# DLRM tower: one-hot lookups moved to split float32r tables and overlapped with the previous tile, double-buffered gathers, unrolled tile loop

A Trainium2 kernel in raw Bass, reviewed for correctness before it was run.

## The reference

~~~python
import numpy as np
import jax
import jax.numpy as jnp
def _softmax(x, axis=-1):
    return jax.nn.softmax(x, axis=axis)
def _gelu(x):
    return jax.nn.gelu(x, approximate=True)
def _silu(x):
    return jax.nn.silu(x)
def _sigmoid(x):
    return jax.nn.sigmoid(x)
def _layernorm(x, axis=-1, eps=1e-05):
    m = jnp.mean(x, axis=axis, keepdims=True)
    v = jnp.var(x, axis=axis, keepdims=True)
    return (x - m) / jnp.sqrt(v + eps)
def _scatter_add(tgt, idx, src, axis=0):
    return tgt.at[idx].add(src)
def _segment_sum(src, seg, n):
    return jax.ops.segment_sum(src, seg, n)
kernel_name = 'mk_dlrm_tower_d1_rec_r8_bd556e'
def setup_inputs(seed: int=0):
    np.random.seed(seed)
    _w = jnp.asarray
    def _rec_inputs():
        import jax
        import jax.numpy as jnp
        _tk = jax.random.key(seed)
        ids = jnp.stack([jax.random.randint(jax.random.fold_in(_tk, 200 + f), (512,), 0, v, jnp.int32) for f, v in enumerate([1250, 1000, 1250, 125000, 12500, 12500, 12500, 1250, 1000, 1000, 1000, 1250, 12500, 12500, 12500, 12500, 1250, 12500, 1000, 1000, 1000, 1250, 1000, 1250, 1250, 1000])], axis=1)
        tbl_0 = 0.05 * jax.random.normal(jax.random.fold_in(_tk, 500 + 0), (1250, 128), jnp.float32)
        tbl_1 = 0.05 * jax.random.normal(jax.random.fold_in(_tk, 500 + 1), (1000, 128), jnp.float32)
        tbl_2 = 0.05 * jax.random.normal(jax.random.fold_in(_tk, 500 + 2), (1250, 128), jnp.float32)
        tbl_3 = 0.05 * jax.random.normal(jax.random.fold_in(_tk, 500 + 3), (125000, 128), jnp.float32)
        tbl_4 = 0.05 * jax.random.normal(jax.random.fold_in(_tk, 500 + 4), (12500, 128), jnp.float32)
        tbl_5 = 0.05 * jax.random.normal(jax.random.fold_in(_tk, 500 + 5), (12500, 128), jnp.float32)
        tbl_6 = 0.05 * jax.random.normal(jax.random.fold_in(_tk, 500 + 6), (12500, 128), jnp.float32)
        tbl_7 = 0.05 * jax.random.normal(jax.random.fold_in(_tk, 500 + 7), (1250, 128), jnp.float32)
        tbl_8 = 0.05 * jax.random.normal(jax.random.fold_in(_tk, 500 + 8), (1000, 128), jnp.float32)
        tbl_9 = 0.05 * jax.random.normal(jax.random.fold_in(_tk, 500 + 9), (1000, 128), jnp.float32)
        tbl_10 = 0.05 * jax.random.normal(jax.random.fold_in(_tk, 500 + 10), (1000, 128), jnp.float32)
        tbl_11 = 0.05 * jax.random.normal(jax.random.fold_in(_tk, 500 + 11), (1250, 128), jnp.float32)
        tbl_12 = 0.05 * jax.random.normal(jax.random.fold_in(_tk, 500 + 12), (12500, 128), jnp.float32)
        tbl_13 = 0.05 * jax.random.normal(jax.random.fold_in(_tk, 500 + 13), (12500, 128), jnp.float32)
        tbl_14 = 0.05 * jax.random.normal(jax.random.fold_in(_tk, 500 + 14), (12500, 128), jnp.float32)
        tbl_15 = 0.05 * jax.random.normal(jax.random.fold_in(_tk, 500 + 15), (12500, 128), jnp.float32)
        tbl_16 = 0.05 * jax.random.normal(jax.random.fold_in(_tk, 500 + 16), (1250, 128), jnp.float32)
        tbl_17 = 0.05 * jax.random.normal(jax.random.fold_in(_tk, 500 + 17), (12500, 128), jnp.float32)
        tbl_18 = 0.05 * jax.random.normal(jax.random.fold_in(_tk, 500 + 18), (1000, 128), jnp.float32)
        tbl_19 = 0.05 * jax.random.normal(jax.random.fold_in(_tk, 500 + 19), (1000, 128), jnp.float32)
        tbl_20 = 0.05 * jax.random.normal(jax.random.fold_in(_tk, 500 + 20), (1000, 128), jnp.float32)
        tbl_21 = 0.05 * jax.random.normal(jax.random.fold_in(_tk, 500 + 21), (1250, 128), jnp.float32)
        tbl_22 = 0.05 * jax.random.normal(jax.random.fold_in(_tk, 500 + 22), (1000, 128), jnp.float32)
        tbl_23 = 0.05 * jax.random.normal(jax.random.fold_in(_tk, 500 + 23), (1250, 128), jnp.float32)
        tbl_24 = 0.05 * jax.random.normal(jax.random.fold_in(_tk, 500 + 24), (1250, 128), jnp.float32)
        tbl_25 = 0.05 * jax.random.normal(jax.random.fold_in(_tk, 500 + 25), (1000, 128), jnp.float32)
        _rk = jax.random.fold_in(_tk, 7)
        r_dense_x = -0.000514642 + 1.00011 * jax.random.normal(jax.random.fold_in(_rk, 101), (512, 128), jnp.float32)
        W_top1 = 0.0456912 * jax.random.normal(jax.random.fold_in(_tk, 801), (479, 512), jnp.float32)
        W_top2 = 0.0441942 * jax.random.normal(jax.random.fold_in(_tk, 802), (512, 256), jnp.float32)
        W_top3 = 0.0625 * jax.random.normal(jax.random.fold_in(_tk, 803), (256, 1), jnp.float32)
        b_top1 = jnp.zeros((512,), jnp.float32)
        b_top2 = jnp.zeros((256,), jnp.float32)
        return (r_dense_x, ids, tbl_0, tbl_1, tbl_2, tbl_3, tbl_4, tbl_5, tbl_6, tbl_7, tbl_8, tbl_9, tbl_10, tbl_11, tbl_12, tbl_13, tbl_14, tbl_15, tbl_16, tbl_17, tbl_18, tbl_19, tbl_20, tbl_21, tbl_22, tbl_23, tbl_24, tbl_25, W_top1, b_top1, W_top2, b_top2, W_top3)
    r_dense_x, ids, tbl_0, tbl_1, tbl_2, tbl_3, tbl_4, tbl_5, tbl_6, tbl_7, tbl_8, tbl_9, tbl_10, tbl_11, tbl_12, tbl_13, tbl_14, tbl_15, tbl_16, tbl_17, tbl_18, tbl_19, tbl_20, tbl_21, tbl_22, tbl_23, tbl_24, tbl_25, W_top1, b_top1, W_top2, b_top2, W_top3 = _rec_inputs()
    def _L0_rec_setup():
        import jax, jax.numpy as jnp
        import numpy as np
        F = 26
        D = 128
        B = 2048
        _TRIU_I, _TRIU_J = np.triu_indices(F + 1, k=1)
        _TRIU_I = jnp.asarray(_TRIU_I)
        _TRIU_J = jnp.asarray(_TRIU_J)
        key = jax.random.key(seed)
        k1, k2 = jax.random.split(key)
        sparse_x = jax.random.normal(k1, (B, F, D), dtype=jnp.float32)
        dense_x = jax.random.normal(k2, (B, D), dtype=jnp.float32)
        return {'sparse_x': sparse_x, 'dense_x': dense_x}
    _L0_rec_all = _L0_rec_setup()
    _L0_rec_in = {k: v for k, v in _L0_rec_all.items() if k in ()}
    del _L0_rec_all
    return {'r_dense_x': r_dense_x, 'ids': ids, 'tbl_0': tbl_0, 'tbl_1': tbl_1, 'tbl_2': tbl_2, 'tbl_3': tbl_3, 'tbl_4': tbl_4, 'tbl_5': tbl_5, 'tbl_6': tbl_6, 'tbl_7': tbl_7, 'tbl_8': tbl_8, 'tbl_9': tbl_9, 'tbl_10': tbl_10, 'tbl_11': tbl_11, 'tbl_12': tbl_12, 'tbl_13': tbl_13, 'tbl_14': tbl_14, 'tbl_15': tbl_15, 'tbl_16': tbl_16, 'tbl_17': tbl_17, 'tbl_18': tbl_18, 'tbl_19': tbl_19, 'tbl_20': tbl_20, 'tbl_21': tbl_21, 'tbl_22': tbl_22, 'tbl_23': tbl_23, 'tbl_24': tbl_24, 'tbl_25': tbl_25, 'W_top1': W_top1, 'b_top1': b_top1, 'W_top2': W_top2, 'b_top2': b_top2, 'W_top3': W_top3}
def reference(r_dense_x, ids, tbl_0, tbl_1, tbl_2, tbl_3, tbl_4, tbl_5, tbl_6, tbl_7, tbl_8, tbl_9, tbl_10, tbl_11, tbl_12, tbl_13, tbl_14, tbl_15, tbl_16, tbl_17, tbl_18, tbl_19, tbl_20, tbl_21, tbl_22, tbl_23, tbl_24, tbl_25, W_top1, b_top1, W_top2, b_top2, W_top3):
    import jax
    import jax.numpy as jnp
    def _L0_rec_ref(sparse_x, dense_x):
        import jax, jax.numpy as jnp
        import numpy as np
        F = 26
        D = 128
        B = 2048
        _TRIU_I, _TRIU_J = np.triu_indices(F + 1, k=1)
        _TRIU_I = jnp.asarray(_TRIU_I)
        _TRIU_J = jnp.asarray(_TRIU_J)
        combined = jnp.concatenate([sparse_x, dense_x[:, None, :]], axis=1)
        interact = jnp.einsum('bfd,bgd->bfg', combined, combined)
        return interact[:, _TRIU_I, _TRIU_J]
    e = jnp.stack([tbl_0[ids[:, 0]], tbl_1[ids[:, 1]], tbl_2[ids[:, 2]], tbl_3[ids[:, 3]], tbl_4[ids[:, 4]], tbl_5[ids[:, 5]], tbl_6[ids[:, 6]], tbl_7[ids[:, 7]], tbl_8[ids[:, 8]], tbl_9[ids[:, 9]], tbl_10[ids[:, 10]], tbl_11[ids[:, 11]], tbl_12[ids[:, 12]], tbl_13[ids[:, 13]], tbl_14[ids[:, 14]], tbl_15[ids[:, 15]], tbl_16[ids[:, 16]], tbl_17[ids[:, 17]], tbl_18[ids[:, 18]], tbl_19[ids[:, 19]], tbl_20[ids[:, 20]], tbl_21[ids[:, 21]], tbl_22[ids[:, 22]], tbl_23[ids[:, 23]], tbl_24[ids[:, 24]], tbl_25[ids[:, 25]]], axis=1)
    z = _L0_rec_ref(e, r_dense_x)
    z = z.reshape(z.shape[0], -1)
    h = jnp.concatenate([z, r_dense_x], axis=1)
    h = jnp.maximum(h @ W_top1 + b_top1, 0.0)
    h = jnp.maximum(h @ W_top2 + b_top2, 0.0)
    y = h @ W_top3
    return y
_drawn_inputs = setup_inputs
def setup_inputs(seed=0):
    import zlib
    import numpy as np
    out = dict(_drawn_inputs(seed))
    spreads = {'b_top1': (0.0, 0.1), 'b_top2': (0.0, 0.1)}
    factors = {}
    for name, (base, spread) in spreads.items():
        noise = np.random.default_rng([zlib.crc32(name.encode()), seed]).standard_normal(out[name].shape)
        drawn = base * np.exp(spread * noise) if base else spread * noise
        out[name] = jnp.asarray(drawn.astype(out[name].dtype))
    for name, factor in factors.items():
        out[name] = (out[name] * factor).astype(out[name].dtype)
    return out
~~~

## The kernel before

This version passed the check below.

~~~python
from contextlib import ExitStack
import concourse.bass as bass
from concourse import mybir
F32 = mybir.dt.float32
I32 = mybir.dt.int32
ALU = mybir.AluOpType
ACT = mybir.ActivationFunctionType
P = 128
BATCH = 512
TILES = BATCH // P
FEATURES = 26
DIM = 128
SLOTS = FEATURES + 1
N1, N2 = 512, 256
C1, C2 = N1 // P, N2 // P
ONEHOT = [1, 8, 9, 10]
ROWS = 1000
RP = 125
RC = ROWS // RP
GATHERED = [f for f in range(FEATURES) if f not in ONEHOT]
SLOT_OF = ONEHOT + GATHERED + [FEATURES]
GROUP = 4
GROUPS = -(-SLOTS // GROUP)
HALF = 3
S = 4
R = P // S
FP = 32
QUADS = 4
RQ = R // QUADS
J = 4
NI = -(-SLOTS // J)
RECT = [2 * i * (i - 1) for i in range(NI + 1)]
PLACES = RECT[NI] + (J - 1) * NI
BANK = 512
def pair_places():
    for g in range(SLOTS):
        i, j = divmod(g, J)
        for f in range(g):
            place = RECT[i] + f if f < J * i else RECT[NI] + (J - 1) * i + f - J * i
            yield place, j, f, g
def dlrm_tower(nc, dense, ids, tables, w1_pairs, w1_dense, b1, w2, b2, w3, out):
    with ExitStack() as ctx:
        def sb(name, shape, dt=F32):
            return ctx.enter_context(nc.sbuf_tensor(name, shape, dt))
        def sem(name):
            return ctx.enter_context(nc.semaphore(name))
        ones = sb("ones", [P, P])
        ident = sb("ident", [P, P])
        row_id = sb("row_id", [P, RC])
        table_sb = [sb(f"table{k}", [RP, RC * DIM]) for k in range(len(ONEHOT))]
        w1p_sb = sb("w1p_sb", [PLACES, J, N1])
        w1d_sb = sb("w1d_sb", [DIM, N1])
        w2_sb = sb("w2_sb", [P, C1, N2])
        w3_sb = sb("w3_sb", [P, C2])
        b1_sb = sb("b1_sb", [P, C1])
        b2_sb = sb("b2_sb", [P, C2])
        idx = [sb(f"idx{h}", [P, FEATURES], I32) for h in range(2)]
        ids_all = sb("ids_all", [P, TILES, FEATURES], I32)
        ids_f = sb("ids_f", [P, TILES, len(ONEHOT)])
        diag = sb("diag", [P, len(ONEHOT), P])
        onehot = sb("onehot", [RP, len(ONEHOT), RC, P])
        x = sb("x", [P, SLOTS, DIM])
        xt = sb("xt", [P, P, FP])
        dense_t = sb("dense_t", [P, S, R])
        gram = sb("gram", [P, SLOTS, R])
        pairs = sb("pairs", [P, S, PLACES])
        zt = sb("zt", [PLACES, S, J, R])
        h1 = sb("h1", [P, C1, P])
        h2 = sb("h2", [P, C2, P])
        y_row = sb("y_row", [1, BATCH])
        bank_t = [ctx.enter_context(nc.psum_tensor(f"bank_t{i}", [P, BANK], F32)) for i in range(2)]
        bank_g = [ctx.enter_context(nc.psum_tensor(f"bank_g{i}", [P, 2, BANK], F32)) for i in range(2)]
        bank_m = [ctx.enter_context(nc.psum_tensor(f"bank_m{i}", [P, BANK], F32)) for i in range(2)]
        idx_loaded = [sem(f"idx_loaded{h}") for h in range(2)]
        dense_loaded = sem("dense_loaded")
        ids_loaded = sem("ids_loaded")
        tables_loaded = sem("tables_loaded")
        weights_loaded = sem("weights_loaded")
        landed = {s: sem(f"landed{s}") for s in range(len(ONEHOT), FEATURES)}
        ones_ready = sem("ones_ready")
        const_ready = sem("const_ready")
        pads_ready = sem("pads_ready")
        ids_f_ready = sem("ids_f_ready")
        diag_ready = sem("diag_ready")
        id_rows_ready = sem("id_rows_ready")
        onehot_ready = sem("onehot_ready")
        group_ready = sem("group_ready")
        xt_dve, xt_act = sem("xt_dve"), sem("xt_act")
        gram_ready = sem("gram_ready")
        gram_dve, gram_act = sem("gram_dve"), sem("gram_act")
        fold_ready = sem("fold_ready")
        pairs_dve, pairs_act = sem("pairs_dve"), sem("pairs_act")
        zt_ready = sem("zt_ready")
        zt_dve, zt_act = sem("zt_dve"), sem("zt_act")
        h1_ready = sem("h1_ready")
        h1_dve, h1_act = sem("h1_dve"), sem("h1_act")
        h2_ready = sem("h2_ready")
        h2_dve, h2_act = sem("h2_dve"), sem("h2_act")
        y_ready = sem("y_ready")
        y_done = sem("y_done")
        stored = sem("stored")
        ids_tiles = ids.rearrange("(p t) f -> p t f", t=TILES)
        dense_tiles = dense.rearrange("(p t) d -> p t d", t=TILES)
        XT_DVE = GROUPS // 2 + 2
        XT_ACT = GROUPS // 2
        def group_slots(g):
            return range(GROUP * g, min(GROUP * g + GROUP, SLOTS))
        block = ctx.enter_context(nc.Block())
        @block.sync
        def _(sp):
            sp.dma_start(idx[0][:, :], ids_tiles[:, 0, :]).then_inc(idx_loaded[0], 16)
            sp.dma_start(idx[1][:, :], ids_tiles[:, 0, :]).then_inc(idx_loaded[1], 16)
            sp.dma_start(ids_all[:, :, :], ids_tiles).then_inc(ids_loaded, 16)
            sp.dma_start(x[:, FEATURES, :], dense_tiles[:, 0, :]).then_inc(dense_loaded, 16)
            for k, f in enumerate(ONEHOT):
                sp.dma_start(table_sb[k][:, :], tables[f].rearrange("(p c) d -> p (c d)", c=RC)).then_inc(tables_loaded, 16)
            with sp.Fori(1, TILES) as t:
                sp.wait_ge(group_ready, GROUPS * t - (GROUPS - 1 - HALF))
                sp.nop(nofuse=True)
                sp.dma_start(idx[0][:, :], ids_tiles[:, bass.ds(t, 1), :]).then_inc(idx_loaded[0], 16)
                sp.wait_ge(group_ready, GROUPS * t)
                sp.nop(nofuse=True)
                sp.dma_start(idx[1][:, :], ids_tiles[:, bass.ds(t, 1), :]).then_inc(idx_loaded[1], 16)
                sp.dma_start(x[:, FEATURES, :], dense_tiles[:, bass.ds(t, 1), :]).then_inc(dense_loaded, 16)
            sp.wait_ge(y_done, TILES)
            sp.dma_start(out.rearrange("b o -> o b"), y_row[:, :]).then_inc(stored, 16)
            sp.wait_ge(stored, 16)
        @block.gpsimd
        def _(pool):
            pool.wait_ge(ones_ready, 1)
            pool.affine_select(out=ident[:, :], in_=ones[:, :], compare_op=ALU.is_equal, fill=0.0, base=0,
                               pattern=[[-1, P]], channel_multiplier=1).then_inc(const_ready, 1)
            pool.iota(row_id[:, :], [[1, RC]], base=0, channel_multiplier=RC,
                      allow_small_or_imprecise_dtypes=True).then_inc(const_ready, 1)
            with pool.Fori(0, TILES) as t:
                for h in range(2):
                    pool.wait_ge(idx_loaded[h], 16 * t + 16)
                    pool.nop(nofuse=True)
                    for g in (range(1, HALF + 1) if h == 0 else range(HALF + 1, GROUPS)):
                        for s in group_slots(g):
                            if s < FEATURES:
                                f = SLOT_OF[s]
                                pool.indirect_dma_start(
                                    x[:, s, :], None, tables[f][:, :],
                                    bass.IndirectOffsetOnAxis(ap=idx[h][:, f:f + 1], axis=0)).then_inc(landed[s], 16)
        @block.tensor
        def _(pe):
            def id_rows(t):
                pe.wait_ge(diag_ready, t + 1)
                pe.matmul(bank_t[1][:, :], ones[:, :], diag[:, :, :], start=True, stop=True).then_inc(id_rows_ready, 1)
            def look_up(t):
                for k in range(len(ONEHOT)):
                    pe.wait_ge(onehot_ready, len(ONEHOT) * t + k + 1)
                    for c in range(RC):
                        mm = pe.matmul(bank_t[0][:, k * P:(k + 1) * P], table_sb[k][:, c * DIM:(c + 1) * DIM],
                                       onehot[:, k, c, :], start=(c == 0), stop=(c == RC - 1))
                mm.then_inc(group_ready, 1)
            def turn_group(t, g):
                if g >= 3 and g % 2 == 1:
                    pe.wait_ge(xt_act, XT_ACT * t + g // 2)
                if g >= 2 and g % 2 == 0:
                    pe.wait_ge(xt_dve, XT_DVE * t + g // 2)
                for n, s in enumerate(group_slots(g)):
                    if s < FEATURES:
                        pe.wait_ge(landed[s], 16 * t + 16)
                    else:
                        pe.wait_ge(dense_loaded, 16 * t + 16)
                    mm = pe.transpose(bank_t[g % 2][:, n * P:(n + 1) * P], x[:, s, :], ident[:, :])
                mm.then_inc(group_ready, 1)
            def grams(t):
                pe.wait_ge(xt_dve, XT_DVE * t + XT_DVE)
                pe.wait_ge(xt_act, XT_ACT * t + XT_ACT)
                for q in range(QUADS):
                    if q >= 2:
                        pe.wait_ge(gram_dve, QUADS * t + q - 1)
                        pe.wait_ge(gram_act, QUADS * t + q - 1)
                    for n in range(RQ):
                        p0 = S * (q * RQ + n)
                        at = SLOTS * S * (n % GROUP)
                        mm = pe.matmul(bank_g[q % 2][:, n // GROUP, at:at + SLOTS * S], xt[:, p0:p0 + S, :],
                                       xt[:, p0:p0 + S, 0:SLOTS], start=True, stop=True)
                    mm.then_inc(gram_ready, 1)
            def fold(t):
                pe.wait_ge(gram_dve, QUADS * t + QUADS)
                pe.wait_ge(gram_act, QUADS * t + QUADS)
                for i in range(NI):
                    g0, g1 = J * i, min(J * i + J, SLOTS)
                    mm = pe.transpose(bank_g[0][0:(g1 - g0) * R, i // GROUP, (i % GROUP) * P:(i % GROUP + 1) * P],
                                      gram[:, g0:g1, :], ident[:, :])
                    if i % GROUP == GROUP - 1 or i == NI - 1:
                        mm.then_inc(fold_ready, 1)
            def turn_pairs(t):
                pe.wait_ge(pairs_dve, t + 1)
                pe.wait_ge(pairs_act, t + 1)
                for s in range(S):
                    mm = pe.transpose(bank_g[1][0:PLACES, s // 2, (s % 2) * P:(s % 2 + 1) * P],
                                      pairs[:, s, :], ident[:, :])
                    if s % 2 == 1:
                        mm.then_inc(zt_ready, 1)
            def layer_1(t):
                for n in range(C1):
                    pe.matmul(bank_m[n // 2][:, (n % 2) * P:(n % 2 + 1) * P], w1d_sb[:, n * P:(n + 1) * P],
                              dense_t[:, :, :], start=(n % 2 == 0), stop=False, skip_group_check=True)
                pe.wait_ge(zt_dve, t + 1)
                pe.wait_ge(zt_act, t + 1)
                for n in range(C1):
                    for j in range(J):
                        mm = pe.matmul(bank_m[n // 2][:, (n % 2) * P:(n % 2 + 1) * P], w1p_sb[:, j, n * P:(n + 1) * P],
                                       zt[:, :, j, :], start=False, stop=(j == J - 1), skip_group_check=True)
                    if n % 2 == 1:
                        mm.then_inc(h1_ready, 1)
            def layer_2(t):
                for n in range(C1):
                    if n == 0:
                        pe.wait_ge(h1_dve, t + 1)
                    if n == 2:
                        pe.wait_ge(h1_act, t + 1)
                    for m in range(C2):
                        mm = pe.matmul(bank_g[0][:, m, 0:P], w2_sb[:, n, m * P:(m + 1) * P], h1[:, n, :],
                                       start=(n == 0), stop=(n == C1 - 1))
                        if n == C1 - 1:
                            mm.then_inc(h2_ready, 1)
            def layer_3(t):
                pe.wait_ge(h2_dve, t + 1)
                pe.wait_ge(h2_act, t + 1)
                for m in range(C2):
                    mm = pe.matmul(bank_m[0][0:1, 0:P], w3_sb[:, m:m + 1], h2[:, m, :], start=(m == 0), stop=(m == C2 - 1))
                mm.then_inc(y_ready, 1)
            pe.wait_ge(const_ready, 2)
            pe.wait_ge(pads_ready, 2)
            pe.wait_ge(tables_loaded, 16 * len(ONEHOT))
            pe.wait_ge(weights_loaded, 16 * 6)
            with pe.Fori(0, TILES) as t:
                id_rows(t)
                look_up(t)
                for g in range(1, GROUPS):
                    turn_group(t, g)
                grams(t)
                fold(t)
                turn_pairs(t)
                layer_1(t)
                layer_2(t)
                layer_3(t)
        def move_group(eng_copy, g):
            slots = group_slots(g)
            n = len(slots)
            return eng_copy(xt[:, :, slots[0]:slots[0] + n],
                            bank_t[g % 2][:, 0:n * P].rearrange("d (s p) -> d p s", p=P))
        def move_gram(eng_copy, q, s):
            rows = slice(FP * s, FP * s + FP)
            src = bank_g[q % 2][rows, :, 0:GROUP * S * SLOTS].rearrange("f b (r s g) -> f b r s g", r=GROUP, s=S)
            dst = gram[rows, :, q * RQ:(q + 1) * RQ].rearrange("f g (b r) -> f b r g", b=2)
            return eng_copy(dst, src[:, :, :, s, :])
        def move_pairs(eng_copy, b):
            i0, i1 = GROUP * b, min(GROUP * b + GROUP, NI)
            for i in range(max(i0, 1), i1):
                np_ = (min(J * i + J, SLOTS) - J * i) * R
                src = bank_g[0][0:np_, b, (i - i0) * P:(i - i0 + 1) * P].rearrange("p (s f) -> p s f", s=S)
                eng_copy(pairs[0:np_, :, RECT[i]:RECT[i + 1]], src[:, :, 0:J * i])
            for j in range(1, J):
                n = (i1 if J * (i1 - 1) + j < SLOTS else i1 - 1) - i0
                rows = slice(R * j, R * j + R)
                src = bank_g[0][rows, b, 0:BANK].rearrange("p (i s f) -> p i s f", i=GROUP, s=S)
                dst = pairs[rows, :, RECT[NI]:].rearrange("p s (i f) -> p i s f", f=J - 1)
                for f in range(j):
                    start = J * i0 + f
                    last = eng_copy(dst[:, i0:i0 + n, :, f],
                                    diagonal(bank_g[0], rows, b, start, n))
            return last
        def diagonal(bank, rows, b, start, n):
            flat = bank[rows, b, :]
            ap = bass.AP(flat.tensor, flat.offset + start, [list(flat.ap[0]), [P + J, n], [FP, S]])
            return ap
        @block.vector
        def _(dve):
            def copy(o, i):
                return dve.tensor_copy(o, i)
            def make_onehots(t):
                dve.tensor_tensor(diag[:, :, :], ident[:, None, :].to_broadcast([P, len(ONEHOT), P]),
                                  ids_f[:, bass.ds(t, 1), :].rearrange("p a k -> p (a k)")[:, :, None].to_broadcast([P, len(ONEHOT), P]),
                                  ALU.mult).then_inc(diag_ready, 1)
                dve.wait_ge(id_rows_ready, t + 1)
                for k in range(len(ONEHOT)):
                    dve.tensor_tensor(onehot[:, k, :, :],
                                      bank_t[1][0:RP, None, k * P:(k + 1) * P].to_broadcast([RP, RC, P]),
                                      row_id[0:RP, :, None].to_broadcast([RP, RC, P]),
                                      ALU.is_equal).then_inc(onehot_ready, 1)
            dve.memset(ones[:, :], 1.0).then_inc(ones_ready, 1)
            dve.memset(xt[:, :, SLOTS:], 0.0).then_inc(pads_ready, 1)
            dve.memset(pairs[:, :, :], 0.0).then_inc(pads_ready, 1)
            dve.wait_ge(ids_loaded, 16)
            for k, f in enumerate(ONEHOT):
                dve.tensor_copy(ids_f[:, :, k:k + 1], ids_all[:, :, f:f + 1]).then_inc(ids_f_ready, 1)
            dve.wait_ge(ids_f_ready, len(ONEHOT))
            dve.wait_ge(const_ready, 2)
            dve.wait_ge(pads_ready, 2)
            dve.wait_ge(weights_loaded, 16 * 6)
            with dve.Fori(0, TILES) as t:
                make_onehots(t)
                for g in range(0, GROUPS, 2):
                    dve.wait_ge(group_ready, GROUPS * t + g + 1)
                    move_group(copy, g).then_inc(xt_dve, 1)
                n = FEATURES % GROUP
                dve.tensor_copy(dense_t[:, :, :], bank_t[0][:, n * P:(n + 1) * P].rearrange("d (r s) -> d s r", s=S)).then_inc(xt_dve, 1)
                for q in range(QUADS):
                    dve.wait_ge(gram_ready, QUADS * t + q + 1)
                    move_gram(copy, q, 0)
                    move_gram(copy, q, 1).then_inc(gram_dve, 1)
                dve.wait_ge(fold_ready, 2 * t + 1)
                move_pairs(copy, 0).then_inc(pairs_dve, 1)
                dve.wait_ge(zt_ready, 2 * t + 1)
                dve.tensor_copy(zt[:, 0:2, :, :], bank_g[1][0:PLACES, 0, 0:2 * P]).then_inc(zt_dve, 1)
                dve.wait_ge(h1_ready, 2 * t + 1)
                for n in range(2):
                    last = dve.tensor_scalar(h1[:, n, :], bank_m[0][:, n * P:(n + 1) * P], b1_sb[:, n:n + 1], 0.0,
                                             ALU.add, ALU.max)
                last.then_inc(h1_dve, 1)
                dve.wait_ge(h2_ready, 2 * t + 1)
                dve.tensor_scalar(h2[:, 0, :], bank_g[0][:, 0, 0:P], b2_sb[:, 0:1], 0.0, ALU.add, ALU.max).then_inc(h2_dve, 1)
                dve.wait_ge(y_ready, t + 1)
                dve.tensor_copy(y_row.rearrange("o (r s t) -> o t s r", s=S, t=TILES)[:, bass.ds(t, 1), :, :],
                                bank_m[0][0:1, 0:P].rearrange("o (s r) -> o s r", s=S)).then_inc(y_done, 1)
        @block.scalar
        def _(act):
            def copy(o, i):
                return act.copy(o, i)
            act.dma_start(w1p_sb[:, :, :], w1_pairs).then_inc(weights_loaded, 16)
            act.dma_start(w1d_sb[:, :], w1_dense).then_inc(weights_loaded, 16)
            act.dma_start(w2_sb[:, :, :], w2.rearrange("(c p) n -> p c n", p=P)).then_inc(weights_loaded, 16)
            act.dma_start(w3_sb[:, :], w3).then_inc(weights_loaded, 16)
            act.dma_start(b1_sb[:, :], b1).then_inc(weights_loaded, 16)
            act.dma_start(b2_sb[:, :], b2).then_inc(weights_loaded, 16)
            act.wait_ge(weights_loaded, 16 * 6)
            act.wait_ge(pads_ready, 2)
            with act.Fori(0, TILES) as t:
                for g in range(1, GROUPS, 2):
                    act.wait_ge(group_ready, GROUPS * t + g + 1)
                    move_group(copy, g).then_inc(xt_act, 1)
                for q in range(QUADS):
                    act.wait_ge(gram_ready, QUADS * t + q + 1)
                    move_gram(copy, q, 2)
                    move_gram(copy, q, 3).then_inc(gram_act, 1)
                act.wait_ge(fold_ready, 2 * t + 2)
                move_pairs(copy, 1).then_inc(pairs_act, 1)
                act.wait_ge(zt_ready, 2 * t + 2)
                act.copy(zt[:, 2:4, :, :], bank_g[1][0:PLACES, 1, 0:2 * P]).then_inc(zt_act, 1)
                act.wait_ge(h1_ready, 2 * t + 2)
                for n in range(2, 4):
                    last = act.activation(h1[:, n, :], bank_m[1][:, (n - 2) * P:(n - 1) * P], ACT.Relu, bias=b1_sb[:, n:n + 1])
                last.then_inc(h1_act, 1)
                act.wait_ge(h2_ready, 2 * t + 2)
                act.activation(h2[:, 1, :], bank_g[0][:, 1, 0:P], ACT.Relu, bias=b2_sb[:, 1:2]).then_inc(h2_act, 1)
def kernel(**inputs):
    import numpy as np
    import concourse.bacc as bacc
    from concourse.bass_utils import run_bass_kernel_spmd
    w1 = np.asarray(inputs["W_top1"])
    n_pairs = SLOTS * (SLOTS - 1) // 2
    w1_pairs = np.zeros((PLACES, J, N1), w1.dtype)
    for place, j, f, g in pair_places():
        a, b = sorted((SLOT_OF[f], SLOT_OF[g]))
        w1_pairs[place, j] = w1[a * SLOTS - a * (a + 1) // 2 + b - a - 1]
    data = {
        "dense": np.asarray(inputs["r_dense_x"]),
        "ids": np.asarray(inputs["ids"]),
        "w1_pairs": w1_pairs,
        "w1_dense": w1[n_pairs:],
        "b1": np.asarray(inputs["b_top1"]).reshape(C1, P).T,
        "w2": np.asarray(inputs["W_top2"]),
        "b2": np.asarray(inputs["b_top2"]).reshape(C2, P).T,
        "w3": np.asarray(inputs["W_top3"]).reshape(C2, P).T,
    }
    for f in range(FEATURES):
        data[f"table_{f}"] = np.asarray(inputs[f"tbl_{f}"])
    nc = bacc.Bacc("TRN2", target_bir_lowering=False, num_devices=1)
    arrays, aps = {}, {}
    for name, a in data.items():
        arrays[f"in_{name}"] = np.ascontiguousarray(a)
        aps[name] = nc.dram_tensor(f"in_{name}", a.shape, mybir.dt.from_np(a.dtype), kind="ExternalInput").ap()
    out = nc.dram_tensor("out_y", (BATCH, 1), F32, kind="ExternalOutput").ap()
    dlrm_tower(nc, aps["dense"], aps["ids"], [aps[f"table_{f}"] for f in range(FEATURES)], aps["w1_pairs"],
               aps["w1_dense"], aps["b1"], aps["w2"], aps["b2"], aps["w3"], out)
    r = run_bass_kernel_spmd(nc, [arrays], core_ids=[0])
    return r.results[0]["out_y"]
~~~

## The change

The change speeds up the tower by unrolling the four batch tiles and doing the next tile's one-hot table lookups in the gaps of the current tile's PE work. A fifth 1000-row table moves from gathering to one-hot matmul. The resident tables are split into a high and a low float32r part, so that the faster matmul dtype still reproduces the fp32 rows. All ids and dense rows are loaded once, and gathered rows go into two alternating `x` buffers so the pool queue can run ahead of the PE.

~~~diff
--- before.py
+++ after.py
@@ -2,8 +2,11 @@
 import concourse.bass as bass
 from concourse import mybir
 F32 = mybir.dt.float32
 I32 = mybir.dt.int32
+U32 = mybir.dt.uint32
+F32R = mybir.dt.float32r
+HIGH_BITS = 0xFFFFF000
 ALU = mybir.AluOpType
 ACT = mybir.ActivationFunctionType
 P = 128
 BATCH = 512
@@ -12,17 +15,17 @@
 DIM = 128
 SLOTS = FEATURES + 1
 N1, N2 = 512, 256
 C1, C2 = N1 // P, N2 // P
-ONEHOT = [1, 8, 9, 10]
+ONEHOT = [1, 8, 9, 10, 18]
 ROWS = 1000
 RP = 125
 RC = ROWS // RP
+K = len(ONEHOT)
 GATHERED = [f for f in range(FEATURES) if f not in ONEHOT]
 SLOT_OF = ONEHOT + GATHERED + [FEATURES]
 GROUP = 4
 GROUPS = -(-SLOTS // GROUP)
-HALF = 3
 S = 4
 R = P // S
 FP = 32
 QUADS = 4
@@ -44,23 +47,27 @@
             return ctx.enter_context(nc.sbuf_tensor(name, shape, dt))
         def sem(name):
             return ctx.enter_context(nc.semaphore(name))
         ones = sb("ones", [P, P])
+        ones_r = sb("ones_r", [P, P], F32R)
         ident = sb("ident", [P, P])
         row_id = sb("row_id", [P, RC])
-        table_sb = [sb(f"table{k}", [RP, RC * DIM]) for k in range(len(ONEHOT))]
+        raw = [sb(f"raw{k}", [RP, RC * DIM]) for k in range(K)]
+        upper = [sb(f"upper{i}", [RP, RC * DIM]) for i in range(2)]
+        table_hi = [sb(f"table_hi{k}", [RP, RC * DIM], F32R) for k in range(K)]
+        table_lo = [sb(f"table_lo{k}", [RP, RC * DIM], F32R) for k in range(K)]
         w1p_sb = sb("w1p_sb", [PLACES, J, N1])
         w1d_sb = sb("w1d_sb", [DIM, N1])
         w2_sb = sb("w2_sb", [P, C1, N2])
         w3_sb = sb("w3_sb", [P, C2])
         b1_sb = sb("b1_sb", [P, C1])
         b2_sb = sb("b2_sb", [P, C2])
-        idx = [sb(f"idx{h}", [P, FEATURES], I32) for h in range(2)]
-        ids_all = sb("ids_all", [P, TILES, FEATURES], I32)
-        ids_f = sb("ids_f", [P, TILES, len(ONEHOT)])
-        diag = sb("diag", [P, len(ONEHOT), P])
-        onehot = sb("onehot", [RP, len(ONEHOT), RC, P])
-        x = sb("x", [P, SLOTS, DIM])
+        ids_sb = sb("ids_sb", [P, TILES, FEATURES], I32)
+        ids_f = sb("ids_f", [P, TILES, K])
+        diag = sb("diag", [P, K, P], F32R)
+        onehot = sb("onehot", [RP, K, RC, P], F32R)
+        dense_sb = sb("dense_sb", [P, TILES, DIM])
+        x = [sb(f"x{b}", [P, FEATURES - K, DIM]) for b in range(2)]
         xt = sb("xt", [P, P, FP])
         dense_t = sb("dense_t", [P, S, R])
         gram = sb("gram", [P, SLOTS, R])
         pairs = sb("pairs", [P, S, PLACES])
@@ -70,14 +77,16 @@
         y_row = sb("y_row", [1, BATCH])
         bank_t = [ctx.enter_context(nc.psum_tensor(f"bank_t{i}", [P, BANK], F32)) for i in range(2)]
         bank_g = [ctx.enter_context(nc.psum_tensor(f"bank_g{i}", [P, 2, BANK], F32)) for i in range(2)]
         bank_m = [ctx.enter_context(nc.psum_tensor(f"bank_m{i}", [P, BANK], F32)) for i in range(2)]
-        idx_loaded = [sem(f"idx_loaded{h}") for h in range(2)]
         dense_loaded = sem("dense_loaded")
         ids_loaded = sem("ids_loaded")
-        tables_loaded = sem("tables_loaded")
+        table_loaded = [sem(f"table_loaded{k}") for k in range(K)]
+        upper_ready = sem("upper_ready")
+        hi_ready = sem("hi_ready")
+        lo_ready = sem("lo_ready")
         weights_loaded = sem("weights_loaded")
-        landed = {s: sem(f"landed{s}") for s in range(len(ONEHOT), FEATURES)}
+        landed = {s: sem(f"landed{s}") for s in range(K, FEATURES)}
         ones_ready = sem("ones_ready")
         const_ready = sem("const_ready")
         pads_ready = sem("pads_ready")
         ids_f_ready = sem("ids_f_ready")
@@ -107,22 +116,11 @@
             return range(GROUP * g, min(GROUP * g + GROUP, SLOTS))
         block = ctx.enter_context(nc.Block())
         @block.sync
         def _(sp):
-            sp.dma_start(idx[0][:, :], ids_tiles[:, 0, :]).then_inc(idx_loaded[0], 16)
-            sp.dma_start(idx[1][:, :], ids_tiles[:, 0, :]).then_inc(idx_loaded[1], 16)
-            sp.dma_start(ids_all[:, :, :], ids_tiles).then_inc(ids_loaded, 16)
-            sp.dma_start(x[:, FEATURES, :], dense_tiles[:, 0, :]).then_inc(dense_loaded, 16)
+            sp.dma_start(ids_sb[:, :, :], ids_tiles).then_inc(ids_loaded, 16)
             for k, f in enumerate(ONEHOT):
-                sp.dma_start(table_sb[k][:, :], tables[f].rearrange("(p c) d -> p (c d)", c=RC)).then_inc(tables_loaded, 16)
-            with sp.Fori(1, TILES) as t:
-                sp.wait_ge(group_ready, GROUPS * t - (GROUPS - 1 - HALF))
-                sp.nop(nofuse=True)
-                sp.dma_start(idx[0][:, :], ids_tiles[:, bass.ds(t, 1), :]).then_inc(idx_loaded[0], 16)
-                sp.wait_ge(group_ready, GROUPS * t)
-                sp.nop(nofuse=True)
-                sp.dma_start(idx[1][:, :], ids_tiles[:, bass.ds(t, 1), :]).then_inc(idx_loaded[1], 16)
-                sp.dma_start(x[:, FEATURES, :], dense_tiles[:, bass.ds(t, 1), :]).then_inc(dense_loaded, 16)
+                sp.dma_start(raw[k][:, :], tables[f].rearrange("(p c) d -> p (c d)", c=RC)).then_inc(table_loaded[k], 16)
             sp.wait_ge(y_done, TILES)
             sp.dma_start(out.rearrange("b o -> o b"), y_row[:, :]).then_inc(stored, 16)
             sp.wait_ge(stored, 16)
         @block.gpsimd
@@ -131,42 +129,54 @@
             pool.affine_select(out=ident[:, :], in_=ones[:, :], compare_op=ALU.is_equal, fill=0.0, base=0,
                                pattern=[[-1, P]], channel_multiplier=1).then_inc(const_ready, 1)
             pool.iota(row_id[:, :], [[1, RC]], base=0, channel_multiplier=RC,
                       allow_small_or_imprecise_dtypes=True).then_inc(const_ready, 1)
-            with pool.Fori(0, TILES) as t:
-                for h in range(2):
-                    pool.wait_ge(idx_loaded[h], 16 * t + 16)
-                    pool.nop(nofuse=True)
-                    for g in (range(1, HALF + 1) if h == 0 else range(HALF + 1, GROUPS)):
-                        for s in group_slots(g):
-                            if s < FEATURES:
-                                f = SLOT_OF[s]
-                                pool.indirect_dma_start(
-                                    x[:, s, :], None, tables[f][:, :],
-                                    bass.IndirectOffsetOnAxis(ap=idx[h][:, f:f + 1], axis=0)).then_inc(landed[s], 16)
+            pool.wait_ge(ids_loaded, 16)
+            for t in range(TILES):
+                for g in range(K // GROUP, GROUPS):
+                    if t >= 2:
+                        pool.wait_ge(group_ready, GROUPS * (t - 2) + g + 1)
+                    for s in group_slots(g):
+                        if K <= s < FEATURES:
+                            f = SLOT_OF[s]
+                            pool.indirect_dma_start(
+                                x[t % 2][:, s - K, :], None, tables[f][:, :],
+                                bass.IndirectOffsetOnAxis(ap=ids_sb[:, t, f:f + 1], axis=0)).then_inc(landed[s], 16)
         @block.tensor
         def _(pe):
             def id_rows(t):
                 pe.wait_ge(diag_ready, t + 1)
-                pe.matmul(bank_t[1][:, :], ones[:, :], diag[:, :, :], start=True, stop=True).then_inc(id_rows_ready, 1)
-            def look_up(t):
-                for k in range(len(ONEHOT)):
-                    pe.wait_ge(onehot_ready, len(ONEHOT) * t + k + 1)
-                    for c in range(RC):
-                        mm = pe.matmul(bank_t[0][:, k * P:(k + 1) * P], table_sb[k][:, c * DIM:(c + 1) * DIM],
-                                       onehot[:, k, c, :], start=(c == 0), stop=(c == RC - 1))
-                mm.then_inc(group_ready, 1)
+                for b, k0 in enumerate(range(0, K, GROUP)):
+                    k1 = min(k0 + GROUP, K)
+                    mm = pe.matmul(bank_m[1 - b][:, 0:(k1 - k0) * P], ones_r[:, :], diag[:, k0:k1, :], start=True, stop=True)
+                mm.then_inc(id_rows_ready, 1)
+            def look_up(t, k):
+                if t == 0:
+                    pe.wait_ge(hi_ready, k + 1)
+                    pe.wait_ge(lo_ready, k + 1)
+                pe.wait_ge(onehot_ready, K * t + k + 1)
+                for c in range(RC):
+                    for part, table in enumerate((table_hi, table_lo)):
+                        mm = pe.matmul(bank_t[k // GROUP % 2][:, k % GROUP * P:(k % GROUP + 1) * P],
+                                       table[k][:, c * DIM:(c + 1) * DIM], onehot[:, k, c, :],
+                                       start=(c == 0 and part == 0), stop=(c == RC - 1 and part == 1))
+                if k % GROUP == GROUP - 1:
+                    mm.then_inc(group_ready, 1)
             def turn_group(t, g):
                 if g >= 3 and g % 2 == 1:
                     pe.wait_ge(xt_act, XT_ACT * t + g // 2)
                 if g >= 2 and g % 2 == 0:
                     pe.wait_ge(xt_dve, XT_DVE * t + g // 2)
                 for n, s in enumerate(group_slots(g)):
+                    if s < K:
+                        continue
                     if s < FEATURES:
                         pe.wait_ge(landed[s], 16 * t + 16)
+                        rows = x[t % 2][:, s - K, :]
                     else:
-                        pe.wait_ge(dense_loaded, 16 * t + 16)
-                    mm = pe.transpose(bank_t[g % 2][:, n * P:(n + 1) * P], x[:, s, :], ident[:, :])
+                        pe.wait_ge(dense_loaded, 16)
+                        rows = dense_sb[:, t, :]
+                    mm = pe.transpose(bank_t[g % 2][:, n * P:(n + 1) * P], rows, ident[:, :])
                 mm.then_inc(group_ready, 1)
             def grams(t):
                 pe.wait_ge(xt_dve, XT_DVE * t + XT_DVE)
                 pe.wait_ge(xt_act, XT_ACT * t + XT_ACT)
@@ -196,12 +206,13 @@
                     mm = pe.transpose(bank_g[1][0:PLACES, s // 2, (s % 2) * P:(s % 2 + 1) * P],
                                       pairs[:, s, :], ident[:, :])
                     if s % 2 == 1:
                         mm.then_inc(zt_ready, 1)
-            def layer_1(t):
+            def layer_1(t, look_up_next):
                 for n in range(C1):
                     pe.matmul(bank_m[n // 2][:, (n % 2) * P:(n % 2 + 1) * P], w1d_sb[:, n * P:(n + 1) * P],
                               dense_t[:, :, :], start=(n % 2 == 0), stop=False, skip_group_check=True)
+                look_up_next()
                 pe.wait_ge(zt_dve, t + 1)
                 pe.wait_ge(zt_act, t + 1)
                 for n in range(C1):
                     for j in range(J):
@@ -225,23 +236,38 @@
                 pe.wait_ge(h2_act, t + 1)
                 for m in range(C2):
                     mm = pe.matmul(bank_m[0][0:1, 0:P], w3_sb[:, m:m + 1], h2[:, m, :], start=(m == 0), stop=(m == C2 - 1))
                 mm.then_inc(y_ready, 1)
-            pe.wait_ge(const_ready, 2)
+            pe.wait_ge(const_ready, 3)
             pe.wait_ge(pads_ready, 2)
-            pe.wait_ge(tables_loaded, 16 * len(ONEHOT))
-            pe.wait_ge(weights_loaded, 16 * 6)
-            with pe.Fori(0, TILES) as t:
-                id_rows(t)
-                look_up(t)
-                for g in range(1, GROUPS):
+            id_rows(0)
+            for k in range(K):
+                look_up(0, k)
+            for t in range(TILES):
+                fill = iter(range(K) if t + 1 < TILES else ())
+                def look_up_next():
+                    for k in fill:
+                        look_up(t + 1, k)
+                        break
+                if t + 1 < TILES:
+                    id_rows(t + 1)
+                for g in range(K // GROUP, GROUPS):
                     turn_group(t, g)
                 grams(t)
+                look_up_next()
                 fold(t)
+                look_up_next()
                 turn_pairs(t)
-                layer_1(t)
+                if t + 1 < TILES:
+                    pe.wait_ge(onehot_ready, K * (t + 2))
+                if t == 0:
+                    pe.wait_ge(weights_loaded, 16 * 6)
+                layer_1(t, look_up_next)
+                look_up_next()
                 layer_2(t)
+                look_up_next()
                 layer_3(t)
+                look_up_next()
         def move_group(eng_copy, g):
             slots = group_slots(g)
             n = len(slots)
             return eng_copy(xt[:, :, slots[0]:slots[0] + n],
@@ -274,33 +300,52 @@
         @block.vector
         def _(dve):
             def copy(o, i):
                 return dve.tensor_copy(o, i)
-            def make_onehots(t):
-                dve.tensor_tensor(diag[:, :, :], ident[:, None, :].to_broadcast([P, len(ONEHOT), P]),
-                                  ids_f[:, bass.ds(t, 1), :].rearrange("p a k -> p (a k)")[:, :, None].to_broadcast([P, len(ONEHOT), P]),
+            def make_diag(t):
+                dve.tensor_tensor(diag[:, :, :], ident[:, None, :].to_broadcast([P, K, P]),
+                                  ids_f[:, t, :, None].to_broadcast([P, K, P]),
                                   ALU.mult).then_inc(diag_ready, 1)
-                dve.wait_ge(id_rows_ready, t + 1)
-                for k in range(len(ONEHOT)):
-                    dve.tensor_tensor(onehot[:, k, :, :],
-                                      bank_t[1][0:RP, None, k * P:(k + 1) * P].to_broadcast([RP, RC, P]),
-                                      row_id[0:RP, :, None].to_broadcast([RP, RC, P]),
-                                      ALU.is_equal).then_inc(onehot_ready, 1)
+            def make_onehot(t, k):
+                bank = bank_m[1 - k // GROUP]
+                dve.tensor_tensor(onehot[:, k, :, :],
+                                  bank[0:RP, None, k % GROUP * P:(k % GROUP + 1) * P].to_broadcast([RP, RC, P]),
+                                  row_id[0:RP, :, None].to_broadcast([RP, RC, P]),
+                                  ALU.is_equal).then_inc(onehot_ready, 1)
             dve.memset(ones[:, :], 1.0).then_inc(ones_ready, 1)
+            dve.wait_ge(ones_ready, 1)
+            dve.tensor_copy(ones_r[:, :], ones[:, :]).then_inc(const_ready, 1)
             dve.memset(xt[:, :, SLOTS:], 0.0).then_inc(pads_ready, 1)
             dve.memset(pairs[:, :, :], 0.0).then_inc(pads_ready, 1)
             dve.wait_ge(ids_loaded, 16)
             for k, f in enumerate(ONEHOT):
-                dve.tensor_copy(ids_f[:, :, k:k + 1], ids_all[:, :, f:f + 1]).then_inc(ids_f_ready, 1)
-            dve.wait_ge(ids_f_ready, len(ONEHOT))
-            dve.wait_ge(const_ready, 2)
-            dve.wait_ge(pads_ready, 2)
-            dve.wait_ge(weights_loaded, 16 * 6)
-            with dve.Fori(0, TILES) as t:
-                make_onehots(t)
+                dve.tensor_copy(ids_f[:, :, k:k + 1], ids_sb[:, :, f:f + 1]).then_inc(ids_f_ready, 1)
+            dve.wait_ge(ids_f_ready, K)
+            dve.wait_ge(const_ready, 3)
+            make_diag(0)
+            dve.wait_ge(id_rows_ready, 1)
+            for k in range(K):
+                make_onehot(0, k)
+            for k in range(K):
+                dve.wait_ge(table_loaded[k], 16)
+                if k >= 2:
+                    dve.wait_ge(hi_ready, k - 1)
+                dve.tensor_scalar(upper[k % 2].bitcast(U32)[:, :], raw[k].bitcast(U32)[:, :], HIGH_BITS, None,
+                                  ALU.bitwise_and).then_inc(upper_ready, 1)
+                dve.wait_ge(upper_ready, k + 1)
+                dve.tensor_tensor(table_lo[k][:, :], raw[k][:, :], upper[k % 2][:, :], ALU.subtract).then_inc(lo_ready, 1)
+            for t in range(TILES):
+                if t + 1 < TILES:
+                    dve.wait_ge(id_rows_ready, t + 1)
+                    make_diag(t + 1)
                 for g in range(0, GROUPS, 2):
                     dve.wait_ge(group_ready, GROUPS * t + g + 1)
                     move_group(copy, g).then_inc(xt_dve, 1)
+                    if t + 1 < TILES and g >= (2 if K > GROUP else 0):
+                        dve.wait_ge(id_rows_ready, t + 2)
+                        n_oh = range(3) if g == 2 else range(3, K) if g == 4 else ()
+                        for k in n_oh:
+                            make_onehot(t + 1, k)
                 n = FEATURES % GROUP
                 dve.tensor_copy(dense_t[:, :, :], bank_t[0][:, n * P:(n + 1) * P].rearrange("d (r s) -> d s r", s=S)).then_inc(xt_dve, 1)
                 for q in range(QUADS):
                     dve.wait_ge(gram_ready, QUADS * t + q + 1)
@@ -309,31 +354,37 @@
                 dve.wait_ge(fold_ready, 2 * t + 1)
                 move_pairs(copy, 0).then_inc(pairs_dve, 1)
                 dve.wait_ge(zt_ready, 2 * t + 1)
                 dve.tensor_copy(zt[:, 0:2, :, :], bank_g[1][0:PLACES, 0, 0:2 * P]).then_inc(zt_dve, 1)
+                if t == 0:
+                    dve.wait_ge(weights_loaded, 16 * 6)
                 dve.wait_ge(h1_ready, 2 * t + 1)
                 for n in range(2):
                     last = dve.tensor_scalar(h1[:, n, :], bank_m[0][:, n * P:(n + 1) * P], b1_sb[:, n:n + 1], 0.0,
                                              ALU.add, ALU.max)
                 last.then_inc(h1_dve, 1)
                 dve.wait_ge(h2_ready, 2 * t + 1)
                 dve.tensor_scalar(h2[:, 0, :], bank_g[0][:, 0, 0:P], b2_sb[:, 0:1], 0.0, ALU.add, ALU.max).then_inc(h2_dve, 1)
                 dve.wait_ge(y_ready, t + 1)
-                dve.tensor_copy(y_row.rearrange("o (r s t) -> o t s r", s=S, t=TILES)[:, bass.ds(t, 1), :, :],
+                dve.tensor_copy(y_row.rearrange("o (r s t) -> o t s r", s=S, t=TILES)[:, t, :, :],
                                 bank_m[0][0:1, 0:P].rearrange("o (s r) -> o s r", s=S)).then_inc(y_done, 1)
         @block.scalar
         def _(act):
             def copy(o, i):
                 return act.copy(o, i)
+            act.dma_start(dense_sb[:, :, :], dense_tiles).then_inc(dense_loaded, 16)
             act.dma_start(w1p_sb[:, :, :], w1_pairs).then_inc(weights_loaded, 16)
             act.dma_start(w1d_sb[:, :], w1_dense).then_inc(weights_loaded, 16)
             act.dma_start(w2_sb[:, :, :], w2.rearrange("(c p) n -> p c n", p=P)).then_inc(weights_loaded, 16)
             act.dma_start(w3_sb[:, :], w3).then_inc(weights_loaded, 16)
             act.dma_start(b1_sb[:, :], b1).then_inc(weights_loaded, 16)
             act.dma_start(b2_sb[:, :], b2).then_inc(weights_loaded, 16)
+            for k in range(K):
+                act.wait_ge(upper_ready, k + 1)
+                act.copy(table_hi[k][:, :], upper[k % 2][:, :]).then_inc(hi_ready, 1)
             act.wait_ge(weights_loaded, 16 * 6)
             act.wait_ge(pads_ready, 2)
-            with act.Fori(0, TILES) as t:
+            for t in range(TILES):
                 for g in range(1, GROUPS, 2):
                     act.wait_ge(group_ready, GROUPS * t + g + 1)
                     move_group(copy, g).then_inc(xt_act, 1)
                 for q in range(QUADS):
~~~

## The check

The check is the build for the chip, then a run in the instruction-level simulator with its race detector on. The run must end, and the outputs must be finite and agree with the reference within bounds. The ways it can end:

A. it passes
B. a data race: two accesses to the same memory (SBUF, PSUM or DRAM) that nothing orders, a PSUM bank conflict among them
C. a semaphore race: a wait that different increments can meet, or an increment or clear that is not ordered with a wait and can change what the wait sees
D. deadlock or hang: instructions wait on each other for ever, whether the build finds the cycle, the simulator stops, or the run times out
E. NaN or inf turns up in an output or on the way
F. wrong values: finite, but they differ from the reference by more than the check allows
G. a read of memory that was never written or still holds another tile's data, or an access out of bounds
H. the build refuses the kernel: no space, an operand or instruction that the hardware rules do not allow, or a check of the builder such as low-precision accumulation
I. the chip stops the program with an error

## The review, before the run

**Space.** SBUF comes to about 158 KiB per partition, inside trn2's limit. PSUM uses 2 + 4 + 2 = 8 banks.

**`bank_m`, now shared by id rows, layer 1 and layer 3.**
- `id_rows(t+1)` writes both banks at the head of tile t, after `diag_ready >= t+2`. `make_diag(t+1)` follows the previous tile's `y_row` copy on DVE, so that read is over.
- DVE reads the banks in `make_onehot` after `id_rows_ready >= t+2`.
- `pe.wait_ge(onehot_ready, K * (t + 2))` precedes `layer_1`; totals of 10, 15 and 20 match 5 increments per tile. Safe.

**`bank_t`.** `look_up(t+1, k)` starts after `grams(t)` has waited for all 5 `xt_dve` and 3 `xt_act` of the tile. Slot 4 lands in `bank_t[1]` columns 0:128, and `turn_group(t, 1)` skips it and fills the rest. Each accumulation closes before the next `start` in its bank. Safe.

**`group_ready`.** One increment from `look_up` at k=3 plus six from groups 1..6 makes 7 per tile, as every wait assumes. The five lookups fit the six `look_up_next()` calls.

**`onehot` and `diag` reuse.** `make_onehot(t+1, ...)` runs after `group_ready >= 7t+3`, behind every `look_up(t, ...)`. `make_diag(t+1)` waits for `id_rows_ready >= t+1`. Safe.

**`upper`.** DVE waits for `hi_ready >= k-1` before reusing a buffer. Its own earlier subtract is ordered through the `upper_ready` wait of the preceding trip. Safe.

**`const_ready`.** Pool gives 2 and DVE gives 1. Both waits ask for the total of 3, so no subset can meet them.

**Removed `pads_ready` wait on DVE.** PE waits for it before `id_rows(0)`, and DVE then waits for `id_rows_ready`, so the order survives.

**Numerics.** `HIGH_BITS` leaves 11 explicit mantissa bits. The remainder needs at most 12 significant bits, and ids stay below 1000. The split should be exact or nearly so. The U32 immediate and `bitcast` are a small builder risk.

**Weights and dense.** Waits for `weights_loaded` precede first use on PE, DVE and ACT. `dense_loaded` has a single DMA.

**`x` bytes.** For t >= 2 the pool waits for `GROUPS * (t - 2) + g + 1`, so `turn_group(t-2, g)` has read the buffer before it is overwritten. The two buffers do protect the bytes.

**`landed[s]`, the least trusted place.** There is still one semaphore per slot for all tiles, and the consumer waits with `pe.wait_ge(landed[s], 16 * t + 16)`.

Before the change, a tile's gathers needed a new `idx` load. That load waited for the PE to finish the previous tile's group, so at most one gather per `landed[s]` was in flight.

Now `ids_sb` is loaded once, and `if t >= 2:` means tiles 0 and 1 are issued back to back. For slot 5, the gather into `x[0]` adds 16 and the gather into `x[1]` adds 16, and nothing makes the second wait for the first. The PE wait for 16 at tile 0 can therefore be met by the second gather's increments, or by a mix of both.

The same holds later. The tile-2 gather is released by `group_ready >= g+1`, which proves only that tile 0 landed. Tile 1's gather may still be in flight when the PE waits for 32.

Both gathers sit on the pool queue, but that does not order their completions. The Trainium skill, in "DMA: Bandwidth & Descriptors", says that two in-flight DMAs sharing a semaphore can satisfy the earlier wait too soon, and asks for one semaphore per in-flight slot. The code follows that rule elsewhere: `table_loaded[k]` was split per table in this same change. `landed` was not split by `t % 2`.

The simulator would probably compute right values, since the earlier gather normally finishes first. A race detector that looks at which increments can meet a wait should object.

**Deadlock.** No cycle found: the pool's waits look two tiles back, and the DVE table split never waits for PE.

Chances: A 20%, B 6%, C 65%, D 1%, E 1%, F 1%, G 1%, H 4%, I 1%.

Forecast: C

## The result

The version failed with a semaphore race.

~~~text
SemaphoreRace: PE (I-437) waits for semaphore $111 landed5 >= 16, which can be met by Pool (I-69) (incremented it to 16) and also by Pool (I-132) (incremented it to 32): on hardware the wait may pass after either.
~~~

## The repair

A later version passed the same check. Against the failing version:

~~~diff
--- before.py
+++ after.py
@@ -85,7 +85,7 @@
         hi_ready = sem("hi_ready")
         lo_ready = sem("lo_ready")
         weights_loaded = sem("weights_loaded")
-        landed = {s: sem(f"landed{s}") for s in range(K, FEATURES)}
+        landed = [{s: sem(f"landed{b}_{s}") for s in range(K, FEATURES)} for b in range(2)]
         ones_ready = sem("ones_ready")
         const_ready = sem("const_ready")
         pads_ready = sem("pads_ready")
@@ -140,7 +140,7 @@
                             f = SLOT_OF[s]
                             pool.indirect_dma_start(
                                 x[t % 2][:, s - K, :], None, tables[f][:, :],
-                                bass.IndirectOffsetOnAxis(ap=ids_sb[:, t, f:f + 1], axis=0)).then_inc(landed[s], 16)
+                                bass.IndirectOffsetOnAxis(ap=ids_sb[:, t, f:f + 1], axis=0)).then_inc(landed[t % 2][s], 16)
         @block.tensor
         def _(pe):
             def id_rows(t):
@@ -170,7 +170,7 @@
                     if s < K:
                         continue
                     if s < FEATURES:
-                        pe.wait_ge(landed[s], 16 * t + 16)
+                        pe.wait_ge(landed[t % 2][s], 16 * (t // 2) + 16)
                         rows = x[t % 2][:, s - K, :]
                     else:
                         pe.wait_ge(dense_loaded, 16)
~~~

## Which parts matter

Each of these was run through the same check:

- only the part of the repair at lines 88 to 88 (from `landed = {s: sem(f"landed{s}") for s in range(K, FEATURES)}`) of the failing version: was refused by the build ("IndexError: list index out of range /   line 432, in kernel: dlrm_tower(nc, aps["dense"], aps["ids"], [aps[f"table_{f}"] for f in range(FEATURES)], aps["w1_pairs"], /   line 126, in dlrm_tower: @block.gpsimd")
- the repair without its part at lines 143 to 143 (from `bass.IndirectOffsetOnAxis(ap=ids_sb[:, t, f:f + 1], axis=0)).then_inc(`) of the failing version: was refused by the build ("IndexError: list index out of range /   line 432, in kernel: dlrm_tower(nc, aps["dense"], aps["ids"], [aps[f"table_{f}"] for f in range(FEATURES)], aps["w1_pairs"], /   line 126, in dlrm_tower: @block.gpsimd")
- the repair without its part at lines 173 to 173 (from `pe.wait_ge(landed[s], 16 * t + 16)`) of the failing version: was refused by the build ("IndexError: list index out of range /   line 432, in kernel: dlrm_tower(nc, aps["dense"], aps["ids"], [aps[f"table_{f}"] for f in range(FEATURES)], aps["w1_pairs"], /   line 144, in dlrm_tower: @block.tensor")

## Why

**The fault.** Three lines meet. `landed = {s: sem(f"landed{s}") for s in range(K, FEATURES)}` makes one semaphore per slot. The gather ends in `.then_inc(landed[s], 16)` for every tile. The PE waits with `pe.wait_ge(landed[s], 16 * t + 16)`. What makes the sharing unsafe is the new gate on the pool side: `if t >= 2:` before `pool.wait_ge(group_ready, GROUPS * (t - 2) + g + 1)`.

**The count.** K is 5 and GROUP is 4, so the pool starts at group 1, and slot 5 is the first slot that passes `if K <= s < FEATURES`. `landed[5]` gets one increment of 16 per tile: 16 after tile 0, 32 after tile 1. The message's wait is for 16, and `16 * t + 16` equals 16 only at t = 0, so it is the wait in `turn_group(0, 1)`. Increments to 16 and to 32 are those of tiles 0 and 1. Neither tile passes a `group_ready` wait, so nothing makes the tile 1 gather wait for the tile 0 gather to land. Both can be outstanding at once, and the count of 16 does not say whose increments it holds.

Read from the code, the other gathered slots have the same pattern. So do the waits for 32 and 48. The tile 2 gather of group g needs only `group_ready >= g + 1`, which says that the PE has read tile 0's buffer and does not say that tile 1's gather has landed. Tile 3's wait for 64 needs every increment, so no subset can meet it. The tool reported only the first case.

**Why the earlier version was clean.** Each tile's gathers waited for `idx_loaded[h] >= 16 * t + 16`, and that index load waited for `group_ready` of the previous tile's groups. At most one gather per `landed[s]` was outstanding. Loading all ids once into `ids_sb` removed that ordering along with the reload.

**The repair.** `landed` becomes a list of two dictionaries, chosen by `t % 2` as `x` is. The increment goes to `landed[t % 2][s]`, and the wait becomes `16 * (t // 2) + 16`. Tiles 0 and 2 now share a semaphore, as do tiles 1 and 3. The tile 2 gather is issued only after `group_ready >= g + 1`. The PE gives that increment after `turn_group(0, g)` has met its own wait for 16. Tile 3 follows tile 1 in the same way, with `GROUPS + g + 1`. So each semaphore has at most one gather in flight, and each wait can be met by one increment only. This is a real ordering, not a silenced check, and it keeps the two-tile run-ahead.

**What the part runs say.** All three partial repairs were refused with `IndexError: list index out of range`, because `landed[s]` with s of 5 or more indexes a list of two. They show that the three edits belong together as one change of data structure. They do not separate any part's effect on the race.

The rest of the change, such as the split tables, the `bank_m` sharing and the interleaved lookups, is untouched by the repair and passed with it. Gating each gather on the previous tile's group should also order the increments, at the cost of some of the run-ahead; that is not run.

**Not settled.** No run shows whether the failing version's values were right in the simulator, or what the chip returns.

## On a chip

Yes, it could do harm: the Trainium skill, in "DMA: Bandwidth & Descriptors", says a DMA's 16 comes from separate engine completions, and that two DMAs sharing a semaphore let an early wait pass, with stale partitions seen on trn2 in one test program. Here the PE could transpose rows of `x` that have not landed, unwritten in tiles 0 and 1 or left from tile 0 in tile 2, and give wrong scores with no error. This kernel was not run on a chip.

## The review in hindsight

The review forecast C and named the semaphore, slot and pair of gathers that the tool reported. The deciding step was to ask what had ordered successive increments of `landed[s]` before the change. It found that the per-tile index load had done so, and saw that "`if t >= 2:` means tiles 0 and 1 are issued back to back". It kept the safety of the buffers apart from the safety of the count, so the double buffering of `x` did not close the question. The unsplit `landed` beside the split `table_loaded[k]` was a useful contrast.

One closing was too firm: "The two buffers do protect the bytes." That protection runs through `group_ready`, which the PE raises after a transpose gated by `landed[s]`. If that wait passes early, `group_ready` no longer proves that the older gather had finished writing, so the buffer argument depends on the semaphore that the review doubted. The remark that the simulator would probably compute right values is not shown by any run.

## What to carry to other kernels

When a change lets a producer run further ahead, check that each DMA that can be in flight has its own completion semaphore, indexed by the same slot as its buffer, unless every wait on a shared one needs every increment, as the waits for `weights_loaded` do. For each DMA semaphore, ask what keeps the next increment from being issued before the earlier wait is met; issue order on one queue does not do it. When a reload or a wait is removed as redundant, list what else it ordered, since here the per-tile index load was what kept one gather in flight per semaphore.
